# A change to a kernel

A Trainium2 kernel in raw Bass. Each change is traced through the code before it is run; then its result is given, and at the end why.

## The inputs

The reference program's inputs, by name, type and shape:

~~~text
x: float32 [64, 64, 1024]
cond_512: float32 [64, 128]
L0_cond_weights: float32 [4, 64, 64, 3]
L0_cond_biases: float32 [4, 64]
L0_cond_mod_w: float32 [4, 64, 128]
L0_cond_mod_b: float32 [4, 64]
L1_cond_weights: float32 [4, 64, 64, 3]
L1_cond_biases: float32 [4, 64]
L1_cond_mod_w: float32 [4, 64, 128]
L1_cond_mod_b: float32 [4, 64]
L2_cond_weights: float32 [4, 64, 64, 3]
L2_cond_biases: float32 [4, 64]
L2_cond_mod_w: float32 [4, 64, 128]
L2_cond_mod_b: float32 [4, 64]
L3_cond_weights: float32 [4, 64, 64, 3]
L3_cond_biases: float32 [4, 64]
L3_cond_mod_w: float32 [4, 64, 128]
L3_cond_mod_b: float32 [4, 64]
~~~

## The kernel

This version passes the check below. Parts that the changes do not touch are left out, as marked.

~~~python
from contextlib import ExitStack
import numpy as np
import concourse.bass as bass
from concourse import mybir
F32 = mybir.dt.float32
F32R = mybir.dt.float32r
ALU = mybir.AluOpType
ACT = mybir.ActivationFunctionType
IDENT = ACT.Identity
NB, C, L, SD = 64, 64, 1024, 128
NBLK, NLAY, K = 4, 4, 3
NL = NBLK * NLAY
SCALE = 1.0 / float(np.sqrt(C * K ** 2))
EPS = 1e-8
M = L // 2
XW = M + 1
ZPAD = 2
GS = 8
NG = NB // GS
NR = 3
QS = 4
STEPS = [(p % NG, p // NG) for p in range(NG * NBLK)]
NS = len(STEPS)
NN = NS * GS
# ... lines 25 to 30 stand in the diff
TAP_SUMS, FIRST_TAP_SUMS = 21, 4
FIRST = 32
# ... lines 33 to 43 left out
NY, NO, NS_ = 8, 3, 8
# ... lines 45 to 48 left out
LT = {2: 0, 0: 1, 3: 2}
NT = 7
BLUR_E, BLUR_O, BLUR_M, BLUR_SUM = 6.0, 15.0, 20.0, 32.0
KS = 10
PAIR = 2 * (NT + 1) * C
EVEN, ODD, CORR, NONE = slice(1, 8, 2), slice(2, 8, 2), 0, 9
ZP, OP, VG, EP = 0, 2, 4, 6
# ... lines 56 to 76 left out
def build(nc, x, ends, pack, taps, w3in, small, sets, out):
    ctx = ExitStack()
    with ctx:
        def sb(name, shape, dt=F32):
            return ctx.enter_context(nc.sbuf_tensor(name, shape, dt))
        def sem(name):
            return ctx.enter_context(nc.semaphore(name))
        ps = ctx.enter_context(nc.psum_tensor("ps", [128, 8, 512], F32))
# ... lines 85 to 94 left out
        w1h = sb("w1h", [128, NW, 4, C], F32R)
        w1l = sb("w1l", [128, NW, 4, C], F32R)
        w1d = sb("w1d", [128, NW, 4, C], F32R)
# ... lines 98 to 104 left out
        zh = [sb(f"zh{i}", [128, M + 4], F32R) for i in range(2)]
        zl = [sb(f"zl{i}", [128, M + 4], F32R) for i in range(2)]
        w3q = sb("w3q", [128, 2, QS, C])
        w3h = sb("w3h", [128, 2, QS, C], F32R)
        w3l = sb("w3l", [128, QS, C], F32R)
        vf = sb("vf", [128, 3, QS, C])
        vh = sb("vh", [128, 3, QS, C], F32R)
        vl = sb("vl", [128, 2, QS, C], F32R)
        v4 = sb("v4", [128, QS, C])
        kp = sb("kp", [128, KS, 2, C])
        gf = sb("gf", [128, NT, 2, C])
        gh = sb("gh", [128, 3, 2, NT + 1, C], F32R)
        gl = sb("gl", [128, 3, 2, NT + 1, C], F32R)
# ... lines 118 to 124 left out
        warm = sb("warm", [128, GS])
        eps = sb("eps", [128, 1])
        wts = sb("wts", [C, 3, C])
        LC = NLAY * C
# ... lines 129 to 131 left out
        wsq = xcols(0, LC * K)[0:C].rearrange("p (l t c) -> p l t c", l=NLAY, t=K)
        wsum = wsq[:, :, 0, :]
        ssq = xcols(LC * K, LC)[0:C].rearrange("p (l b) -> p l b", l=NLAY)
        sall, dall, var, tmp = (xcols(LC * K + (1 + i) * LC, LC).rearrange("p (l b) -> p l b", l=NLAY) for i in range(4))
# ... lines 136 to 142 left out
        w1T = pk[:, :, OFF_W1T:OFF_W2].rearrange("p k (t c) -> p k t c", t=K)
        w2f = pk[:, :, OFF_W2:OFF_WT].rearrange("p k (j c) -> p k j c", j=4)
        wT2 = pk[:, :, OFF_WT:OFF_W1N].rearrange("p k (l t c) -> p k l t c", l=3, t=K)
        wT = wT2[0:C]
# ... lines 147 to 149 left out
        ot = pk[:, :, OT:OT + NO * C].rearrange("p k (j c) -> p k j c", j=NO)
        st_ = pk[:, :, ST:ST + NSET].rearrange("p k (j c) -> p k j c", j=NS_)
# ... lines 152 to 164 stand in the diff
            "dve_set", "chp"]}
        s_pack = [sem(f"s_pack{k}") for k in range(NBLK)]
        s_taps = [sem(f"s_taps{k}") for k in range(NBLK)]
# ... lines 168 to 179 left out
        def v_at(n):
            if n in V_LATE or n in V_LATE.values():
                return (V_LATE[n] + V_LEAD) // QS if n in V_LATE else None
            q, i = divmod(n + V_LEAD, QS)
            return q if i == 0 and 0 <= q < NQ else None
        def g_at(n):
            if n in G_LATE or n in G_LATE.values():
                return (G_LATE[n] + G_LEAD) // QS if n in G_LATE else None
            q, i = divmod(n + G_LEAD, QS)
            return q if i == 0 and 0 <= q < NQ else None
        def flat(a):
            return a.rearrange("p i t c -> p (i t c)")
        def own(a, h):
            rows, slots = ((slice(0, C), slice(0, NT)), (slice(C, 128), slice(1, NT + 1)))[h % 2]
            return rows, a[rows, h % 3, :, slots, :].rearrange("p i t c -> p t i c")
        def landed(q):
            return 16 * (1 + 2 * q)
        def edge_at(n):
            for k in range(NBLK):
                i = n - k * NB - (EDGE_SLOT if k else FIRST_EDGES)
                if i in EDGE_STEPS:
                    return k, EDGE_STEPS.index(i)
# ... lines 202 to 241 left out
        def _(sp):
# ... lines 243 to 254 left out
            def store(n):
                p, use = pair_of(n)
                st, k, b, sl = where(n)
                if k < NBLK - 1:
                    sp.wait_ge(s["xnew"], n + 1)
                else:
                    sp.wait_ge(s["oed"], b + 1)
                if n == NN - 1:
                    sp.wait_ge(s["xlast"], 1)
                    sp.dma_start(out[b, :, 0:M // 2], X[:, sl, 0:M // 2]).then_inc(s["olast"], 16)
                    sp.wait_ge(s["xlast"], 2)
                    sp.dma_start(out[b, :, M // 2:XW], X[:, sl, M // 2:XW]).then_inc(s_out[p], 16)
                else:
                    sp.dma_start(out[b], X[:, sl, :]).then_inc(s_out[p], 16)
            def spread(q):
                for name, ready, of in (("ghd", "gsh", gh), ("gld", "gsl", gl)):
                    for h in ((2 * q, 2 * q + 1) if q else (1,)):
                        sp.wait_ge(s[ready], h)
                        a = flat(of[:, h % 3]).bitcast(F32)
                        if h % 2 == 0:
                            sp.dma_start(a[C:128, C:], a[0:C, 0:PAIR - C]).then_inc(s[name], 16)
# ... lines 276 to 280 left out
            sp.dma_start(pk[:, 0, OFF_W1T:OFF_W2], pack[0, :, OFF_W1T:OFF_W2]).then_inc(s["w1t"], 16)
            sp.dma_start(pk[0:C, 0, OFF_WT + K * C:OFF_W1N], taps[0, 0:C, K * C:OFF_W1N - OFF_WT]).then_inc(s["wa"], 16)
# ... lines 283 to 319 left out
        def _(pe):
            fl = ps[:, EP:EP + 2, :].rearrange("p k n -> p (k n)")
            def twice(at, n, a, b, first=True, last=True):
                for h in range(2):
                    m = pe.matmul(fl[h * C:(h + 1) * C, at:at + n], a, b, start=first, stop=last, skip_group_check=True)
                return m
            def setup(k, stage):
                if stage == STYLE:
# ... lines 328 to 332 left out
                    m.then_inc(s["Sp"], 1)
                elif stage == DEMOD:
                    pe.wait_ge(s["sq"], k + 1)
                    pe.wait_ge(s["ws"], k)
# ... lines 337 to 339 left out
                    m.then_inc(s["Dp"], 1)
                elif stage == BIAS_U:
                    pe.wait_ge(s["bv1"], k + 1)
                    pe.wait_ge(s["wts"], k + 1)
# ... lines 344 to 347 left out
                elif stage == BIAS_S:
# ... lines 349 to 351 left out
                    m = twice(4 * NB, NB, wts[:, LT[3], :], bv[:, 1, :])
                    m.then_inc(s["bp2"], 1)
            def first_style(l, bank):
                for h in range(2):
# ... lines 356 to 364 stand in the diff
            pe.wait_ge(s["c_small"], 16)
            first_style(2, ZP).then_inc(s["Sp2"], 1)
            idle_products(1)
            pe.wait_ge(s["wsq2"], 1)
            pe.wait_ge(s["sq2"], 1)
            for t in range(K):
                m = twice(512 + 2 * NB, NB, wsq[:, LT[2], t, :], ssq[:, 2, :], t == 0, t == K - 1)
            m.then_inc(s["Dp2"], 1)
            pe.wait_ge(s_pack[0], 16)
# ... lines 374 to 385 stand in the diff
                conv0_high(n)
                conv0_low(n)
            def conv0_high(n):
                k, o = where(n)[1], ps[:, ZP + n % 2, :]
                ah, al, h = w0h[:, k % NW], w0l[:, k % NW], xh[n % 3]
                pe.wait_ge(s["xhi"], n + 1)
                if n >= 2:
                    pe.wait_ge(s["zlo"], n - 1)
# ... lines 394 to 399 left out
            def conv0_low(n):
                k, o = where(n)[1], ps[:, ZP + n % 2, :]
                ah, l = w0h[:, k % NW], xl[n % 3]
                pe.wait_ge(s["xlo"], n + 1)
                for d in range(2):
                    m = add(o, ah[:, 2 * d:2 * d + 2, :], l[:, d:d + M], last=(d == 1))
                m.then_inc(s["conv0"], 1)
            def convg(n):
# ... lines 408 to 410 left out
                if n == NN - 1:
                    pe.wait_ge(s["zlo"], n + 1)
                    pe.wait_ge(s["xnew"], n - 1)
                    for part, name in ((0, "cglast"), (M // 2, "convg")):
                        for j, d in enumerate((1, 0, -1, -2)):
                            c, to = slice(ZPAD + d + part, ZPAD + d + part + M // 2), ps[:, EP if part else OP + b, part:part + M // 2]
                            add(to, h[:, 2 * j:2 * j + 2, :], zh[b][:, c], first=(j == 0))
                            add(to, h[:, 2 * j:2 * j + 2, :], zl[b][:, c])
                            m = add(to, l[:, 2 * j:2 * j + 2, :], zh[b][:, c], last=(j == 3))
                        m.then_inc(s[name], 1)
                    return
                pe.wait_ge(s["zlo"], n + 1)
                if n < 2:
                    pe.wait_ge(s[("gh0", "gh1")[n]], 2)
                elif i == 0 or n == 2:
                    pe.wait_ge(s["ghd"], landed(q))
                if n >= 2:
                    pe.wait_ge(s["xnew"], n - 1)
                for j, c in taps_at:
                    add(o, h[:, j:j + 2, :], zh[b][:, c], first=(j == 0))
                    add(o, h[:, j:j + 2, :], zl[b][:, c])
                if n < 2:
                    pe.wait_ge(s[("gl0", "gl1")[n]], 1)
                elif i == 0 or n == 2:
                    pe.wait_ge(s["gld"], landed(q))
                for j, c in taps_at:
                    m = add(o, l[:, j:j + 2, :], zh[b][:, c], last=(j == 6))
                m.then_inc(s["convg"], 1)
            def v_products(q):
                k = STEPS[q * QS // GS][1]
                wh, wl, wd, wdl = w2h[:, k % NW], w2l[:, k % NW], w2d[:, k % NW], w2dl[:, k % NW]
                a = ps[:, VG, :].rearrange("p (o s c) -> p o s c", o=2, s=QS)
                b = ps[:, VG + 1, 0:QS * C].rearrange("p (s c) -> p s c", s=QS)
                left, right = slice(0, 2), slice(2, 4)
                pe.wait_ge(s["w2hi"], k + 1)
                if q >= 1:
                    pe.wait_ge(s["kev"], q)
                    pe.wait_ge(s["w3h"], q + 1)
                else:
                    pe.wait_ge(s["w3ha"], 1)
                if q == 1:
                    pe.wait_ge(s["kevd"], 1)
# ... lines 453 to 457 left out
                if q:
                    pe.wait_ge(s["w3l"], q + 1)
                else:
                    pe.wait_ge(s["w3la"], 1)
                add(a[:, 0], wh[:, left, :], w3l[:, :, :])
                add(a[:, 1], wh[:, right, :], w3l[:, :, :])
                if q == 0:
                    pe.wait_ge(s["w3l"], 1)
# ... lines 466 to 469 left out
            def k_products(q):
# ... lines 471 to 490 left out
            def edge(k, stage):
# ... lines 492 to 515 left out
                elif stage == 2:
                    pe.wait_ge(s["ye"], k + 1)
                    pe.wait_ge(s_sets[k], 16)
                    if k < NBLK - 1:
                        pe.wait_ge(s["sq"], k + 2)
# ... lines 521 to 525 left out
                else:
# ... lines 527 to 530 left out
                    mm(at(EP + 1, RIGHT, 1, top), ot[:, k, 0, :], se[:, S_R2, :], True, False)
                    mm(at(EP + 1, LEFT, 1, low), ot[:, k, 1, :], se[:, S_L, :], False, True)
# ... lines 533 to 559 stand in the diff
                if n == FIRST_BIAS_U:
                    setup(0, BIAS_U)
                k, stage = edge_at(n)
                if k is not None and stage < 3:
# ... lines 564 to 578 stand in the diff
            act.dma_start(pk[0:C, 0, OFF_WT:OFF_WT + K * C], taps[0, 0:C, 0:K * C]).then_inc(s["wa2"], 16)
            act.dma_start(pk[:, 0, OFF_W2:OFF_WT], pack[0, :, OFF_W2:OFF_WT]).then_inc(s["w2f"], 16)
            fl = ps[:, EP:EP + 2, :].rearrange("p k n -> p (k n)")
            def squares(k):
                act.activation(wsq[:, 0:3], wT[:, k], ACT.Square)
                act.activation(wsq[:, 3], w1T[0:C, k], ACT.Square).then_inc(s["wsq"], 1)
            def w2hi(k):
                if k >= NW:
                    act.wait_ge(s["V"], (k - NW + 1) * NB // QS)
                act.activation(w2h[:, k % NW], w2f[:, k], ACT.Copy)
                act.activation(w2d[0:C, k % NW, 0:K], w2f[0:C, k, 0:K], ACT.Copy)
                act.activation(w2d[C:128, k % NW], w2f[0:C, k], ACT.Copy).then_inc(s["w2hi"], 1)
            def w0hi(k):
                if k >= NW:
                    act.wait_ge(s["conv0"], (k - NW + 1) * NB)
                act.activation(w0h[:, k % NW], w0f[:, k], ACT.Copy).then_inc(s["w0hi"], 1)
            def w1hi(k):
                if k >= NW:
                    act.wait_ge(s["K"], (k - NW + 1) * NB // QS)
                act.activation(w1h[0:C, k % NW, 0:K], w1T[0:C, k], ACT.Copy)
                act.activation(w1h[C:128, k % NW, 1:K + 1], w1T[C:128, k], ACT.Copy)
                act.activation(w1d[:, k % NW, 0:K], w1T[:, k], ACT.Copy).then_inc(s["w1hi"], 1)
            def root(l, count, at=slice(0, NB)):
                act.wait_ge(s["rcp"], count)
                act.activation(dall[:, l, at], tmp[:, l, at], ACT.Sqrt).then_inc(s["sqrt"], 1)
            def setup(k, stage):
                if stage == SQUARES:
                    act.wait_ge(s_pack[k], 16)
                    act.wait_ge(s_taps[k], 16)
                    act.wait_ge(s["Dp"], k)
# ... lines 609 to 615 left out
            def xhi(n):
                st, k, b, sl = where(n)
                act.wait_ge(s["S0"], k + 1)
                if k == 0:
                    p, use = pair_of(n)
                    act.wait_ge(s_in[p], 16 * use)
                else:
                    act.wait_ge(s["eap"], applied(st))
                if n >= 3:
                    act.wait_ge(s["conv0"], n - 2)
                act.activation(xh[n % 3][:, 0:XW], X[:, sl, :], ACT.Copy, scale=tab["S0"][:, k, b:b + 1]) \
                    .then_inc(s["xhi"], 1)
            def zhi(n):
# ... lines 629 to 645 left out
            def w3hi(q):
                act.wait_ge(s["w3q"], q + 1)
                if q >= 1:
                    act.wait_ge(s["V"], q)
                act.activation(w3h[:, :, :, :], w3q[:, :, :, :], ACT.Copy).then_inc(s["w3h"], 1)
            def vfull(q):
                act.wait_ge(s["V"], q + 1)
                if q >= 1:
                    act.wait_ge(s["vl"], q)
                pv = ps[:, VG:VG + 2, :].rearrange("p k (o s c) -> p (k o) s c", s=QS, c=C)[:, 0:3]
                for j in range(QS):
                    st, k, b, sl_ = where(q * QS + j)
                    ins = act.activation(vf[:, :, j, :], pv[:, :, j, :], ACT.Copy, scale=tab["E1"][:, k, b:b + 1])
                ins.then_inc(s["vf"], 1)
            def vhi(q):
                act.wait_ge(s["vf"], q + 1)
                if q >= 1:
                    act.wait_ge(s["K"], q)
                act.activation(vh[:, 0:2, :, :], vf[:, 0:2, :, :], ACT.Copy).then_inc(s["vh"], 1)
                act.activation(vh[0:C, 2, :, :], vf[0:C, 2, :, :], ACT.Copy).then_inc(s["vh2"], 1)
            def evict(q, j, part):
                st, k, b, sl_ = where(q * QS + j)
                rows, i = slice(j // 2 * C, (j // 2 + 1) * C), j % 2
                got = ps[:, VG:VG + 2, :].rearrange("p k (r s c) -> p (k r) s c", r=2, c=C)
                of, to = ((slice(0, C), EVEN), (slice(C, 128), slice(CORR, 8, 2)))[part]
                return act.activation(kp[rows, to, i, :], got[of, :, j, :], ACT.Copy, scale=tab["T1s"][of, k, b:b + 1])
            def kev(q, part):
                if part == 0:
                    act.wait_ge(s["K"], q + 1)
                    act.wait_ge(s["t1s"], STEPS[q * QS // GS][1] + 1)
                    if QS * q >= FIRST:
                        act.wait_ge(s["rest"], 1)
                    act.wait_ge(s["fir"], q)
                for j in range(QS):
                    ins = evict(q, j, part)
                if part == 1:
                    ins.then_inc(s["kev"], 1)
            def ghi(q):
                act.wait_ge(s["fir"], q + 1)
                act.activation(gf[:, 0:NT:NT - 1], kp[:, 1:8:6], ACT.Copy).then_inc(s["gfe"], 1)
                act.wait_ge(s["gfe"], q)
                for h in (2 * q, 2 * q + 1):
                    act.wait_ge(s["convg"], 2 * max(h - 2, 0))
# ... lines 689 to 695 stand in the diff
                act.wait_ge(s["fir"], 1)
                rows, dst = own(gh, 1)
                act.activation(dst, gf[rows], ACT.Copy).then_inc(s["gsh"], 1)
            def glo_copy(i):
                act.wait_ge(s["glf"], i + 1)
                act.activation(gl[C:128, 0, i, 1:NT + 1, :], gl[0:C, 0, i, 0:NT, :].bitcast(F32), ACT.Copy) \
                    .then_inc(s[("gl0", "gl1")[i]], 1)
            first = slice(0, FIRST)
            act.wait_ge(s["warm"], 1)
            act.activation(warm[:, :], warm[:, :], ACT.Sqrt)
            act.wait_ge(s["c_small"], 16)
            act.wait_ge(s["Sp2"], 1)
            act.activation(ssq[:, 2, :], ps[0:C, ZP, 2 * NB:3 * NB], ACT.Square, bias=vec[0:C, 2:3]).then_inc(s["sq2"], 1)
# ... lines 709 to 731 stand in the diff
            act.activation(tab["S0"][:, 0, :], sall[:, 0, :], ACT.Copy).then_inc(s["S0"], 1)
            xhi(0)
            act.wait_ge(s["vfa"], 1)
            act.activation(vh[:, 0:2, :, :], vf[:, 0:2, :, :], ACT.Copy).then_inc(s["vh"], 1)
            act.wait_ge(s["vf"], 1)
            act.activation(vh[0:C, 2, :, :], vf[0:C, 2, :, :], ACT.Copy).then_inc(s["vh2"], 1)
            root(slice(0, NLAY), 2, first)
            w3hi(1)
# ... lines 740 to 769 stand in the diff
                if n + 3 < NN:
# ... lines 771 to 784 stand in the diff
                    vhi(v_at(n - 1))
                k, stages = setup_at(n - 1)
# ... lines 787 to 792 left out
                if n == FIRST_VAR:
                    act.wait_ge(s["Dp"], 1)
                    act.activation(var[:, :, FIRST:], fl[:, 512:512 + LC].rearrange("p (l b) -> p l b", b=NB)[:, :, FIRST:], IDENT,
                                   bias=eps[:, 0:1], scale=SCALE * SCALE).then_inc(s["var0"], 1)
# ... lines 797 to 801 left out
        def _(dve):
            chain, scaled = [0], [0]
            def link(ins):
                chain[0] += 1
                ins.then_inc(s["dve_set"], 1)
                dve.wait_ge(s["dve_set"], chain[0])
# ... lines 808 to 810 left out
            def recip(l, count, at=slice(0, NB)):
                if count > NPART:
                    dve.wait_ge(s["var"], count - NPART)
# ... lines 814 to 822 left out
            def setup(k, stage):
# ... lines 824 to 830 left out
                    dve.tensor_tensor(wsum, wsum, wsq[:, :, 2, :], ALU.add).then_inc(s["ws"], 1)
# ... lines 832 to 834 left out
                    dve.tensor_tensor(ssq, sall[0:C], sall[0:C], ALU.mult).then_inc(s["sq"], 1)
# ... lines 836 to 858 left out
                elif stage == SPLIT_W:
# ... lines 860 to 864 left out
                    for h in range(2):
                        ins = dve.tensor_tensor(w2dl[h * C:(h + 1) * C, k % NW], w2f[0:C, k, 0:2], w2h[0:C, k % NW, 0:2].bitcast(F32),
                                                ALU.subtract)
                    ins.then_inc(s["wl"], 1)
                elif stage == SPLIT_1:
                    dve.wait_ge(s["w1hi"], k + 1)
                    hi, own = w1h[:, k % NW].bitcast(F32), w1d[:, k % NW].bitcast(F32)
# ... lines 872 to 874 left out
                    dve.tensor_tensor(w1d[0:C, k % NW, 3], w1T[0:C, k, 2], own[0:C, 2], ALU.subtract).then_inc(s["w1l"], 1)
# ... lines 876 to 892 left out
            def xlo(n):
                st, k, b, sl = where(n)
                dve.wait_ge(s["xhi"], n + 1)
                dve.scalar_tensor_tensor(xl[n % 3][:, 0:XW], X[:, sl, :], tab["S0"][:, k, b:b + 1],
                                         xh[n % 3][:, 0:XW].bitcast(F32), ALU.mult, ALU.subtract).then_inc(s["xlo"], 1)
            def zlo(n):
                st, k, b, sl = where(n)
                dve.wait_ge(s["zhi"], n + 1)
                dve.scalar_tensor_tensor(zl[n % 2][:, ZPAD:ZPAD + M], ps[:, ZP + n % 2, :], tab["bx"][:, k, b:b + 1],
                                         zh[n % 2][:, ZPAD:ZPAD + M].bitcast(F32), ALU.add, ALU.subtract) \
                    .then_inc(s["zlo"], 1)
            def xnew(n):
                st, k, b, sl = where(n)
                dve.wait_ge(s["convg"], n + 1)
                if k == NBLK - 1:
                    dve.wait_ge(s["xb"], b + 1)
                dve.scalar_tensor_tensor(X[:, sl, 0:M], ps[:, OP + n % 2, :], tab["D3"][:, k, b:b + 1], X[:, sl, 0:M],
                                         ALU.mult, ALU.add).then_inc(s["xnew"], 1)
# ... lines 911 to 919 left out
            def vlo(q):
                dve.wait_ge(s["vh2"], q + 1)
                dve.tensor_tensor(v4[C:128], vf[0:C, 2], vh[0:C, 2].bitcast(F32), ALU.subtract).then_inc(s["v4"], 1)
                dve.wait_ge(s["vh"], q + 1)
                dve.tensor_tensor(vl[:, :, :, :], vf[:, 0:2], vh[:, 0:2].bitcast(F32), ALU.subtract).then_inc(s["vlp"], 1)
                dve.wait_ge(s["v4"], q + 1)
                dve.tensor_tensor(vh[C:128, 2], v4[C:128], vf[C:128, 2], ALU.add).then_inc(s["vl"], 1)
            def step(ins):
                chain[0] += 1
                ins.then_inc(s["dve_set"], 1)
            def settle():
                dve.wait_ge(s["dve_set"], chain[0])
# ... lines 932 to 934 left out
            def fir_even(rows, i):
                step(dve.tensor_tensor(kp[rows, 1, i, :], kp[rows, 1, i, :], kp[rows, CORR, i, :], ALU.add))
                settle()
                step(dve.scalar_tensor_tensor(gf[rows, 1:5, i, :], kp[rows, 1:8:2, i, :], BLUR_O, kp[rows, 3:10:2, i, :],
                                              ALU.mult, ALU.add))
                step(dve.scalar_tensor_tensor(gf[rows, 5, i, :], kp[rows, 7, i, :], BLUR_O, kp[rows, 5, i, :], ALU.mult, ALU.add))
                settle()
                step(more(rows, i, slice(2, 5), slice(1, 6, 2), BLUR_O))
                settle()
                step(dve.tensor_tensor(gf[rows, 3:5, i, :], gf[rows, 3:5, i, :], kp[rows, 1:4:2, i, :], ALU.add))
            def fir_odd(rows, i):
                settle()
                step(more(rows, i, slice(1, 4), ODD, BLUR_E))
                settle()
# ... lines 949 to 960 stand in the diff
                    dve.wait_ge(s["convg"], 2 * max(h - 2, 0))
                    rows, dst = own(gl, h)
                    dve.tensor_tensor(dst, gf[rows], own(gh, h)[1].bitcast(F32), ALU.subtract).then_inc(s["gsl"], 1)
            def glo_first(i):
                dve.wait_ge(s[("gh0", "gh1")[i]], 1)
                dve.tensor_tensor(gl[0:C, 0, i, 0:NT, :], gf[0:C, :, i, :], gh[0:C, 0, i, 0:NT, :].bitcast(F32), ALU.subtract) \
                    .then_inc(s["glf"], 1)
            def glo_rest():
                dve.wait_ge(s["gsh"], 1)
                rows, dst = own(gl, 1)
                dve.tensor_tensor(dst, gf[rows], own(gh, 1)[1].bitcast(F32), ALU.subtract).then_inc(s["gsl"], 1)
# ... lines 972 to 998 left out
                dve.tensor_tensor(w3q[:, part, :, :], w, e, ALU.mult).then_inc(s[("w3qa", "w3q")[part]], 1)
            def w3first_low(part):
                hi = w3h[:, :, :, :].bitcast(F32)
                if part == 0:
                    dve.wait_ge(s["w3ha"], 1)
                    dve.tensor_tensor(w3l[:, :, :], w3q[:, 0], hi[:, 0], ALU.subtract).then_inc(s["w3la"], 1)
                    return
                dve.wait_ge(s["w3h"], 1)
                dve.tensor_tensor(w3h[C:128, 1], w3q[C:128, 1], hi[C:128, 1], ALU.subtract).then_inc(s["w3l"], 1)
            def vfirst():
                dve.wait_ge(s["V"], 1)
                pv = ps[:, VG:VG + 2, :].rearrange("p k (o s c) -> p (k o) s c", s=QS, c=C)
                for o, name in ((slice(0, 2), "vfa"), (slice(2, 3), "vf")):
                    e = tab["E1"][:, 0, 0:QS].unsqueeze(1).unsqueeze(3).broadcast_to([128, o.stop - o.start, QS, C])
                    dve.tensor_tensor(vf[:, o, :, :], pv[:, o], e, ALU.mult).then_inc(s[name], 1)
            def vfirst_low():
                dve.wait_ge(s["vh"], 1)
                dve.tensor_tensor(vl[:, :, :, :], vf[:, 0:2], vh[:, 0:2].bitcast(F32), ALU.subtract).then_inc(s["vlp"], 1)
                dve.wait_ge(s["vh2"], 1)
                dve.tensor_tensor(v4[C:128], vf[0:C, 2], vh[0:C, 2].bitcast(F32), ALU.subtract).then_inc(s["v4"], 1)
                dve.wait_ge(s["v4"], 1)
                dve.tensor_tensor(vh[C:128, 2], v4[C:128], vf[C:128, 2], ALU.add).then_inc(s["vl"], 1)
# ... lines 1021 to 1029 left out
            def first_rest():
# ... lines 1031 to 1035 left out
                first_scales(at).then_inc(s["rest"], 1)
                dve.wait_ge(s["rest"], 1)
            def evict_first(j):
                i, rows = j % 2, slice(j // 2 * C, (j // 2 + 1) * C)
                got = ps[C:128, VG:VG + 2, :].rearrange("p k (r s c) -> p (k r) s c", r=2, c=C)
                return dve.tensor_scalar(kp[rows, CORR:8:2, i, :], got[:, :, j, :], tab["T1s"][C:128, 0, j:j + 1], None, ALU.mult)
# ... lines 1042 to 1054 left out
            dve.wait_ge(s["Sp3"], 1)
# ... lines 1056 to 1059 left out
            link(dve.tensor_tensor(T0["E2"][:, first], sall[:, 3, first], dall[:, 2, first], ALU.mult))
            dve.wait_ge(s["w3in"], 16)
            w3first(0)
            dve.wait_ge(s["w2hi"], 1)
            dve.wait_ge(s["w2f"], 16)
# ... lines 1065 to 1079 stand in the diff
            first_pair(first).then_inc(s["t1s"], 1)
            first_scales(first).then_inc(s["bx0"], 1)
# ... lines 1082 to 1111 stand in the diff
                if due is None and n + 3 < NN:
                    xlo(n + 3)
                xnew(n - 1)
                if due is not None:
                    dve.wait_ge(s["kev"], due + 1)
                    dve.wait_ge(s["gsh"], 2 * due - 1)
                    fir_even(whole, both)
                if n + 1 < NN:
                    zlo(n + 1)
                if due is not None:
                    fir_odd(whole, both).then_inc(s["fir"], 1)
                    if n + 3 < NN:
# ... lines 1124 to 1131 stand in the diff
                        setup(*job)
                k, stages = setup_at(n)
                for stage in stages:
                    setup(k, stage)
                if n == FIRST_RECIP:
                    dve.wait_ge(s["var0"], 1)
# ... lines 1138 to 1146 left out
        def _(pool):
            counts, open_ = {"w3q": 1, "w3l": 1}, {}
            def sig(ins, name="chp", by=1):
                ins.then_inc(s[name], by)
                counts[name] = open_[name] = counts.get(name, 0) + by
            def fence():
                for name, n in open_.items():
                    pool.wait_ge(s[name], n)
                open_.clear()
            def link(ins):
                sig(ins)
                fence()
            def pads(a, cols):
                link(pool.memset(a[:, cols].bitcast(F32), 0.0))
            def w3s(q):
                st, k, b, sl = where(q * QS)
                if k >= 1:
                    pool.wait_ge(s["e2"], k)
                    pool.wait_ge(s["w3rest"], 16)
                pool.wait_ge(s["w3l"], q)
                if QS * q >= FIRST and k == 0:
                    pool.wait_ge(s["rest"], 1)
                e = tab["E2"][:, k, b:b + QS].unsqueeze(1).unsqueeze(3).broadcast_to([128, 2, QS, C])
                w = w3f[:, k, :, :].unsqueeze(2).broadcast_to([128, 2, QS, C])
                sig(pool.tensor_tensor(w3q[:, :, :, :], w, e, ALU.mult), "w3q")
            def w3lo(q):
                pool.wait_ge(s["w3h"], q + 1)
                fence()
                hi = w3h[:, :, :, :].bitcast(F32)
                link(pool.tensor_tensor(w3h[C:128, 1], w3q[C:128, 1], hi[C:128, 1], ALU.subtract))
                sig(pool.tensor_tensor(w3l[:, :, :], w3q[:, 0], hi[:, 0], ALU.subtract), "w3l")
            sig(pool.memset(warm[:, :], 0.0), "warm")
            for a in (w1h, w1l):
                link(pool.memset(a[0:C, :, K, :].bitcast(F32), 0.0))
# ... lines 1181 to 1197 stand in the diff
            link(pool.tensor_tensor(w2dl[0:C, 0], w2f[0:C, 0, 0:2], w2hi[:, 0:2], ALU.subtract))
# ... lines 1199 to 1223 stand in the diff
                if i == 0:
                    if k == 0:
                        pool.wait_ge(s["wb"], 32)
                        pool.wait_ge(s["coef"], 16)
                        pool.wait_ge(s["wa"], 16)
                    pool.wait_ge(s["w1l"], k + 1)
# ... lines 1230 to 1232 left out
                of = (slice(0, NY), slice(NY, NY + NO))[i]
# ... lines 1234 to 1241 left out
            def tap_sums(k):
                if k == 0:
                    pool.wait_ge(s["wa2"], 16)
                    pool.wait_ge(s["wa"], 16)
# ... lines 1246 to 1249 left out
                sig(pool.tensor_tensor(wts[:, :, :], wts[:, :, :], wT[:, k, :, 2, :], ALU.add), "wts")
# ... lines 1251 to 1325 left out
            def finish(n):
                st, k, b, sl = where(n)
                if n < NN - 1:
                    pool.wait_ge(s["xnew"], n + 1)
# ... lines 1330 to 1332 left out
                fence()
                at, to = X[C:128, sl, 0:M:M - 1], X[0:C, sl, 1:M + 1:M - 1]
                sig(pool.tensor_tensor(at, at, ev[C:128], ALU.add))
                sig(pool.tensor_tensor(to, to, ev[0:C], ALU.add), "oed")
# ... lines 1337 to 1346 stand in the diff
                if i == GATHER and st >= 1 and STEPS[st - 1][1] < NBLK - 1:
                    gather(st - 1)
                if ends_at(n) is not None:
# ... lines 1350 to 1415 left out
        for rows, slots in ((slice(0, C), (1, 0, None, 2, 1, 0, None, 2)), (slice(C, 128), (2, 1, 0, None, 0, None, 2, 1))):
# ... lines 1417 to 1428 left out
~~~

## The check

Each version is built for the chip and then run in the instruction-level simulator with its race detector on. The run must end, and the outputs must be finite and agree with the reference within bounds. A version can fail by a data race, a semaphore race, a deadlock, NaN or inf, wrong values, a read of memory that it has not written, or a refusal by the build. The simulator fills memory that was never written with NaN and refuses most reads of bytes that still belong to an earlier tile.

## Change 1, to the kernel above

~~~diff
--- before.py
+++ after.py
@@ -25,6 +25,7 @@
 NQ = NN // QS
 V_LEAD, G_LEAD = 7, 4
 V_LATE, G_LATE = {2: 1}, {1: 0}
+FIRST_GHI = 3
 NW = 2
 FIRST_EDGES, EDGE_SLOT, EDGE_STEPS = 16, 4, (0, 3, 5, 7)
 GATHER, APPLY = 1, 2
@@ -152,13 +153,13 @@
         s = {n: sem(f"s_{n}") for n in [
             "c_small", "w3in",
             "w2hi", "w0hi", "wl", "w2l", "w0l", "w1hi", "w1l", "S0", "t1s", "wsq", "w1t", "w2f", "wa2", "wa", "coef", "w0f", "wb", "w3rest",
-            "w1z", "w3qa", "w3ha", "w3la", "vfa", "kevd", "rest", "Sp3", "ws", "wts", "Sp", "sq", "Dp", "var", "rcp", "var0", "sqrt", "e2", "warm",
+            "w1z", "w1ha", "w3qa", "w3ha", "w3la", "vfa", "kevd", "rest", "Sp3", "ws", "wts", "Sp", "sq", "Dp", "var", "rcp", "var0", "sqrt", "e2", "warm",
             "Sp2", "sall3", "sall", "wsq2", "sq2", "Dp2", "ws0", "glf",
             "bv1", "bp1", "bv2", "bp2", "tabs",
             "z0", "bx0", "idle",
             "xhi", "xlo", "conv0", "zhi", "zlo", "convg", "cglast", "xnew", "xlast", "olast",
             "xb", "oed", "ety", "eto",
-            "w3q", "w3h", "w3l", "V", "vf", "vh", "vh2", "vlp", "v4", "vl", "K", "kev0", "kev", "fir0", "fir",
+            "w3q", "w3h", "w3l", "V", "vf", "vh", "vh2", "vlp", "v4", "vl", "K", "kev", "fir",
             "kz", "gfe", "gh0", "gh1", "gl0", "gl1", "gsh", "gsl", "ghd", "gld",
             "xend", "xr", "xg", "zE", "zv", "ze", "yE", "yv", "ye", "sE", "sv", "se", "oE", "ov", "en",
             "eap",
@@ -356,9 +357,9 @@
                     m = pe.matmul(ps[h * C:(h + 1) * C, bank, l * NB:(l + 1) * NB], mw2first if l == 2 else mwT[:, 0, l, :], styleT,
                                   start=True, stop=True, skip_group_check=True)
                 return m
-            def idle_products(count, of=1):
+            def idle_products(count):
                 for _ in range(count):
-                    pe.matmul(ps[:, OP + 1, 0:256], zl[of][:, ZPAD:ZPAD + 128], zl[of][:, ZPAD:ZPAD + 256], start=True, stop=True,
+                    pe.matmul(ps[:, OP + 1, 0:256], zl[1][:, ZPAD:ZPAD + 128], zl[1][:, ZPAD:ZPAD + 256], start=True, stop=True,
                               skip_group_check=True)
             pe.wait_ge(s["idle"], 1)
             idle_products(6)
@@ -374,12 +375,7 @@
             first_style(3, ZP + 1).then_inc(s["Sp3"], 1)
             first_style(1, EP)
             first_style(0, EP).then_inc(s["Sp"], 1)
-            idle_products(2)
-            pe.wait_ge(s["ws0"], 1)
-            pe.wait_ge(s["sq"], 1)
-            for l in (0, 1, 3):
-                m = twice(512 + l * NB, NB, wsum[:, 3 if l == 1 else LT[l], :], ssq[:, l, :])
-            m.then_inc(s["Dp"], 1)
+            idle_products(6)
             def add(out_ap, a, b, first=False, last=False):
                 return pe.matmul(out_ap, a, b, start=first, stop=last, skip_group_check=True)
             def conv0(n):
@@ -533,27 +529,30 @@
                     mm(at(EP + 1, RIGHT, 1, top), ot[:, k, 1, :], se[:, S_R1, :], False, True)
                     mm(at(EP + 1, RIGHT, 1, low), ot[:, k, 2, :], se[:, S_R, :], True, True).then_inc(s["oE"], 1)
             v_products(0)
-            idle_products(4)
+            pe.wait_ge(s["ws0"], 1)
+            pe.wait_ge(s["sq"], 1)
+            for l in (0, 1, 3):
+                m = twice(512 + l * NB, NB, wsum[:, 3 if l == 1 else LT[l], :], ssq[:, l, :])
+            m.then_inc(s["Dp"], 1)
+            idle_products(2)
             k_products(0)
             conv0(0)
             conv0_high(1)
-            idle_products(5)
+            idle_products(4)
             v_products(1)
-            idle_products(4)
+            idle_products(14)
             pe.wait_ge(s["z0"], 1)
             for n in range(NN):
                 if g_at(n) is not None and n not in G_LATE:
                     k_products(g_at(n))
                 if n == 0:
+                    conv0_low(1)
                     convg(0)
-                    conv0_low(1)
-                elif n == 1:
-                    conv0_high(2)
-                    idle_products(4, 0)
-                    convg(1)
-                    conv0_low(2)
+                    k_products(1)
                 elif n + 1 < NN:
                     conv0(n + 1)
+                if n in V_LATE:
+                    v_products(v_at(n))
                 k, stages = setup_at(n)
                 for stage in stages:
                     setup(k, stage)
@@ -564,15 +563,13 @@
                     edge(k, stage)
                     for job in behind(k, stage):
                         setup(*job)
-                if n > 1:
+                if n > 0:
                     convg(n)
                 if k is not None and stage == 3:
                     edge(k, stage)
                     for job in behind(k, stage):
                         setup(*job)
-                if n in G_LATE:
-                    k_products(g_at(n))
-                if v_at(n) is not None:
+                if v_at(n) is not None and n not in V_LATE:
                     v_products(v_at(n))
         @block.scalar
         def _(act):
@@ -689,7 +686,7 @@
                     rows, dst = own(gh, h)
                     act.activation(dst, gf[rows], ACT.Copy).then_inc(s["gsh"], 1)
             def ghi_first(i):
-                act.wait_ge(s[("fir0", "fir")[i]], 1)
+                act.wait_ge(s["fir"], 1)
                 for rows, to in ((slice(0, C), slice(0, NT)), (slice(C, 128), slice(1, NT + 1))):
                     act.activation(gh[rows, 0, i, to, :], gf[0:C, :, i, :], ACT.Copy).then_inc(s[("gh0", "gh1")[i]], 1)
             def ghi_rest():
@@ -709,23 +706,23 @@
             act.wait_ge(s["w2f"], 16)
             act.activation(w2h[:, 0], w2f[:, 0], ACT.Copy).then_inc(s["w2hi"], 1)
             act.wait_ge(s["w1t"], 16)
-            act.activation(wsq[:, 3], w1T[0:C, 0], ACT.Square)
-            act.wait_ge(s["wa"], 16)
-            act.activation(wsq[:, 1:3], wT[:, 0, 1:3], ACT.Square).then_inc(s["wsq"], 1)
+            act.wait_ge(s["w1z"], 1)
+            act.activation(w1h[0:C, 0, 0:K], w1T[0:C, 0], ACT.Copy)
+            act.activation(w1h[C:128, 0, 1:K + 1], w1T[C:128, 0], ACT.Copy).then_inc(s["w1ha"], 1)
             root(2, 1, first)
             act.wait_ge(s["sall3"], 1)
             act.activation(ssq[:, 3, :], ps[0:C, ZP + 1, 3 * NB:4 * NB], ACT.Square, bias=vec[0:C, 3:4])
             act.wait_ge(s["Sp"], 1)
             act.activation(ssq[:, 1, :], ps[0:C, EP, NB:2 * NB], ACT.Square, bias=vec[0:C, 1:2])
             act.activation(ssq[:, 0, :], ps[0:C, EP, 0:NB], ACT.Square, bias=vec[0:C, 0:1]).then_inc(s["sq"], 1)
-            act.wait_ge(s["w1z"], 1)
-            act.activation(w1h[0:C, 0, 0:K], w1T[0:C, 0], ACT.Copy)
+            act.activation(w1d[:, 0, 0:K], w1T[:, 0], ACT.Copy).then_inc(s["w1hi"], 1)
             act.wait_ge(s["w3qa"], 1)
             act.activation(w3h[:, 0], w3q[:, 0], ACT.Copy).then_inc(s["w3ha"], 1)
+            act.activation(wsq[:, 3], w1T[0:C, 0], ACT.Square)
             act.wait_ge(s["w3q"], 1)
             act.activation(w3h[:, 1], w3q[:, 1], ACT.Copy).then_inc(s["w3h"], 1)
-            act.activation(w1h[C:128, 0, 1:K + 1], w1T[C:128, 0], ACT.Copy)
-            act.activation(w1d[:, 0, 0:K], w1T[:, 0], ACT.Copy).then_inc(s["w1hi"], 1)
+            act.wait_ge(s["wa"], 16)
+            act.activation(wsq[:, 1:3], wT[:, 0, 1:3], ACT.Square).then_inc(s["wsq"], 1)
             act.wait_ge(s["w0f"], 16)
             w0hi(0)
             act.wait_ge(s["sall"], 1)
@@ -740,30 +737,26 @@
             xhi(1)
             act.wait_ge(s["K"], 1)
             act.wait_ge(s["t1s"], 1)
-            evict(0, 0, 0)
-            evict(0, 2, 0).then_inc(s["kev0"], 1)
-            evict(0, 1, 0)
-            evict(0, 3, 0)
-            act.wait_ge(s["kevd"], 1)
-            evict(0, 1, 1)
-            evict(0, 3, 1).then_inc(s["kev"], 1)
+            for j in range(QS):
+                ins = evict(0, j, 0)
+            ins.then_inc(s["kev"], 1)
             zhi(0)
+            vfull(1)
+            vhi(1)
+            xhi(2)
+            w3hi(2)
             act.wait_ge(s["z0"], 1)
             ghi_first(0)
-            xhi(2)
-            vfull(1)
+            zhi(1)
             glo_copy(0)
-            vhi(1)
-            zhi(1)
             ghi_first(1)
             ghi_rest()
+            xhi(3)
             glo_copy(1)
-            xhi(3)
+            kev(1, 0)
             zhi(2)
+            kev(1, 1)
             xhi(4)
-            kev(1, 0)
-            kev(1, 1)
-            w3hi(2)
             for n in range(2, NN):
                 if v_at(n + 1) is not None and n + 1 not in V_LATE:
                     w3hi(v_at(n + 1))
@@ -771,14 +764,16 @@
                     xhi(n + 3)
                 if g_at(n) is not None:
                     kev(g_at(n), 0)
-                if n - 1 in V_LATE:
-                    vfull(v_at(n - 1))
-                    vhi(v_at(n - 1))
+                if n == FIRST_GHI:
+                    ghi(g_at(n - 2))
                 if n + 1 < NN:
                     zhi(n + 1)
+                if n in V_LATE:
+                    vfull(v_at(n))
+                    vhi(v_at(n))
                 if g_at(n) is not None:
                     kev(g_at(n), 1)
-                if g_at(n - 2) is not None:
+                if g_at(n - 2) is not None and n != FIRST_GHI:
                     ghi(g_at(n - 2))
                 if v_at(n - 1) is not None and n - 1 not in V_LATE:
                     vfull(v_at(n - 1))
@@ -949,12 +944,11 @@
                 step(more(rows, i, slice(2, 5), ODD, BLUR_M))
                 settle()
                 return more(rows, i, slice(3, 6), ODD, BLUR_E)
-            def fir_first(i, name):
-                rows = slice(0, 128)
-                fir_even(rows, i)
-                step(dve.tensor_copy(gf[rows, 0:NT:NT - 1, i, :], kp[rows, 1:8:6, i, :]))
-                fir_odd(rows, i).then_inc(s[name], 1)
             whole, both = slice(0, 128), slice(0, 2)
+            def fir_first():
+                fir_even(whole, both)
+                step(dve.tensor_copy(gf[:, 0:NT:NT - 1, :, :], kp[:, 1:8:6, :, :]))
+                fir_odd(whole, both).then_inc(s["fir"], 1)
             def glo(q):
                 for h in (2 * q, 2 * q + 1):
                     dve.wait_ge(s["gsh"], h)
@@ -1065,15 +1059,16 @@
             dve.tensor_tensor(w2l[:, 0], w2f[:, 0], w2h[:, 0].bitcast(F32), ALU.subtract).then_inc(s["w2l"], 1)
             w3first(1)
             w3first_low(0)
+            w3first_low(1)
             dve.wait_ge(s["sq2"], 1)
             dve.tensor_tensor(sall[:, 2], ps[:, ZP, 2 * NB:3 * NB], vec[:, 2:3].broadcast_to([128, NB]), ALU.add)
             dve.wait_ge(s["sq"], 1)
             link(dve.tensor_tensor(sall[:, 0:2], fl[:, 0:2 * NB].rearrange("p (l b) -> p l b", l=2), bc(vec[:, 0:2], NB), ALU.add))
             dve.tensor_tensor(T0["E1"], sall[:, 2, :], sall[:, 1, :], ALU.mult).then_inc(s["sall"], 1)
-            w3first_low(1)
+            dve.wait_ge(s["sall"], 1)
+            vfirst()
             dve.wait_ge(s["Dp"], 1)
             first_var(slice(0, NLAY))
-            vfirst()
             recip(slice(0, NLAY), 2, first)
             vfirst_low()
             newton(slice(0, NLAY), 2, first)
@@ -1082,30 +1077,40 @@
             xlo(0)
             dve.wait_ge(s["t1s"], 1)
             dve.wait_ge(s["K"], 1)
-            step(evict_first(0))
-            evict_first(2).then_inc(s["kevd"], 1)
-            dve.wait_ge(s["kev0"], 1)
+            for j in range(QS):
+                ins = evict_first(j)
+            ins.then_inc(s["kevd"], 1)
+            dve.wait_ge(s["kev"], 1)
             dve.wait_ge(s["kz"], 1)
             dve.wait_ge(s["kevd"], 1)
-            settle()
-            fir_first(slice(0, 1), "fir0")
+            fir_first()
+            xlo(1)
             zlo(0)
             glo_first(0)
-            xlo(1)
-            dve.wait_ge(s["kev"], 1)
-            fir_first(slice(1, 2), "fir")
+            vlo(1)
             zlo(1)
             glo_first(1)
-            vlo(1)
             xlo(2)
             glo_rest()
             step(dve.tensor_copy(T0["D3"][:, first], dall[:, 3, first]))
-            xlo(3)
             settle()
             xnew(0)
+            xlo(3)
             zlo(2)
+            xnew(1)
+            dve.wait_ge(s["kev"], 2)
+            dve.wait_ge(s["gsh"], 1)
+            fir_even(whole, both)
+            zlo(3)
+            fir_odd(whole, both).then_inc(s["fir"], 1)
             xlo(4)
-            for n in range(2, NN):
+            vlo(2)
+            glo(1)
+            xlo(5)
+            xnew(2)
+            zlo(4)
+            xlo(6)
+            for n in range(4, NN):
                 due = g_at(n - 1)
                 if v_at(n - 2) is not None and n - 2 not in V_LATE:
                     vlo(v_at(n - 2))
@@ -1124,8 +1129,6 @@
                         xlo(n + 3)
                 if g_at(n - 2) is not None:
                     glo(g_at(n - 2))
-                if n - 1 in V_LATE:
-                    vlo(v_at(n - 1))
                 if edge_at(n)[0] is not None:
                     edge(*edge_at(n))
                     for job in behind(*edge_at(n)):
@@ -1181,17 +1184,24 @@
                 link(pool.memset(a[C:128, :, 0, :].bitcast(F32), 0.0))
             sig(pool.memset(w1d[C:128, :, K, :].bitcast(F32), 0.0), "w1z")
             fence()
+            for a in (zh[0], zh[1], zl[0], zl[1]):
+                for cols in (slice(0, ZPAD), slice(ZPAD + M, ZPAD + M + 2)):
+                    pads(a, cols)
+            fence()
             pool.wait_ge(s["wa2"], 16)
             sig(pool.tensor_tensor(wsq[:, LT[2]], wT[:, 0, LT[2]], wT[:, 0, LT[2]], ALU.mult), "wsq2")
             fence()
+            link(pool.memset(gh[0:C, :, :, NT, :].bitcast(F32), 0.0))
+            link(pool.memset(gh[C:128, :, :, 0, :].bitcast(F32), 0.0))
             pool.wait_ge(s["w2f"], 16)
             sig(pool.tensor_copy(w2d[0:C, 0, 0:K], w2f[0:C, 0, 0:K]))
             sig(pool.tensor_copy(w2d[C:128, 0], w2f[0:C, 0]))
+            pool.wait_ge(s["w1ha"], 1)
+            pool.wait_ge(s["w1t"], 16)
             fence()
-            pool.wait_ge(s["wsq"], 1)
-            link(pool.tensor_tensor(wsum[:, 1:NLAY], wsq[:, 1:NLAY, 0, :], wsq[:, 1:NLAY, 1, :], ALU.add))
-            sig(pool.tensor_tensor(wsum[:, 1:NLAY], wsum[:, 1:NLAY], wsq[:, 1:NLAY, 2, :], ALU.add), "ws0")
-            fence()
+            hi, own = w1h[:, 0].bitcast(F32), w1d[:, 0].bitcast(F32)
+            link(pool.tensor_tensor(w1l[0:C, 0, 0:K], w1T[0:C, 0], hi[0:C, 0:K], ALU.subtract))
+            link(pool.tensor_tensor(w1l[C:128, 0, 1:K + 1], w1T[C:128, 0], hi[C:128, 1:K + 1], ALU.subtract))
             pool.wait_ge(s["w2hi"], 1)
             w2hi = w2h[0:C, 0].bitcast(F32)
             link(pool.tensor_tensor(w2d[0:C, 0, 3], w2f[0:C, 0, 2], w2hi[:, 2], ALU.subtract))
@@ -1199,25 +1209,20 @@
             sig(pool.tensor_tensor(w2dl[C:128, 0], w2f[0:C, 0, 0:2], w2hi[:, 0:2], ALU.subtract), "wl")
             fence()
             pool.wait_ge(s["w1hi"], 1)
-            pool.wait_ge(s["w1t"], 16)
-            hi, own = w1h[:, 0].bitcast(F32), w1d[:, 0].bitcast(F32)
-            link(pool.tensor_tensor(w1l[0:C, 0, 0:K], w1T[0:C, 0], hi[0:C, 0:K], ALU.subtract))
-            link(pool.tensor_tensor(w1l[C:128, 0, 1:K + 1], w1T[C:128, 0], hi[C:128, 1:K + 1], ALU.subtract))
-            w3s(1)
-            fence()
             link(pool.tensor_tensor(w1dl[:, 0], w1T[:, 0, 0:2], own[:, 0:2], ALU.subtract))
             sig(pool.tensor_tensor(w1d[0:C, 0, 3], w1T[0:C, 0, 2], own[0:C, 2], ALU.subtract), "w1l")
             fence()
+            pool.wait_ge(s["wsq"], 1)
+            link(pool.tensor_tensor(wsum[:, 1:NLAY], wsq[:, 1:NLAY, 0, :], wsq[:, 1:NLAY, 1, :], ALU.add))
+            sig(pool.tensor_tensor(wsum[:, 1:NLAY], wsum[:, 1:NLAY], wsq[:, 1:NLAY, 2, :], ALU.add), "ws0")
+            fence()
+            w3s(1)
             pool.wait_ge(s["w0hi"], 1)
             sig(pool.tensor_tensor(w0l[:, 0], w0f[:, 0], w0h[:, 0].bitcast(F32), ALU.subtract), "w0l")
             fence()
             sig(pool.memset(kp[:, NONE], 0.0), "kz")
-            for a in (zh[0], zh[1], zl[0], zl[1]):
-                for cols in (slice(0, ZPAD), slice(ZPAD + M, ZPAD + M + 2)):
-                    pads(a, cols)
-            for a in (gh, gl):
-                link(pool.memset(a[0:C, :, :, NT, :].bitcast(F32), 0.0))
-                link(pool.memset(a[C:128, :, :, 0, :].bitcast(F32), 0.0))
+            link(pool.memset(gl[0:C, :, :, NT, :].bitcast(F32), 0.0))
+            link(pool.memset(gl[C:128, :, :, 0, :].bitcast(F32), 0.0))
             sig(pool.memset(ye[0:C, Q_R1, :], 0.0), "z0")
             fence()
             def build(k, i):
@@ -1337,10 +1342,11 @@
                 fence()
             pool.wait_ge(s["K"], 1)
             w3lo(1)
-            pool.wait_ge(s["xlo"], 4)
+            w3s(2)
+            pool.wait_ge(s["zlo"], 2)
             for n in range(NN):
                 st, i = divmod(n, GS)
-                if v_at(n + 2) is not None:
+                if v_at(n + 2) is not None and n + 2 not in V_LATE:
                     w3s(v_at(n + 2))
                 for m in finished_at(n):
                     finish(m)
~~~

### Trace

1. Hunks in order.
- Constants: adds FIRST_GHI = 3.
- Semaphores: adds w1ha; drops kev0 and fir0.
- PE: idle_products reads only zl[1]; Dp (bank EP+1) moves behind v_products(0); idle counts change; conv0_low(1) opens n=0; k_products(1) follows convg(0); v_products(2) precedes convg(2).
- ACT: w1h, w1d and wsq reordered; the first four part-0 evictions merge under kev; vfull(1), vhi(1), w3hi(2) and kev(1) move; ghi(1) moves earlier within n=3 and vfull(2) to n=2.
- DVE: one fir_first; vfirst before first_var; evict_first for four j; trips 2 and 3 written out, loop from 4.
- Pool: pads, gh memsets and w1l earlier, ws0 later, w3s(2) before the loop, pacing on zlo 2.

2. Helper values. `if n in V_LATE or n in V_LATE.values()` gives v_at(1)=None, v_at(2)=(1+7)//4=2, v_at(5)=3. Likewise g_at(0)=None, g_at(1)=1, g_at(4)=2. So q=1 of K runs only by the explicit `k_products(1)`, and q=2 of V only by `if n in V_LATE` at n=2. The end of the trip excludes V_LATE. No product is doubled or lost.

3. Start-up cycle? ACT reaches w1ha with w1t and w1z, both available without ACT's later work. Pool then writes w1l and w2dl (wl). ACT passes root(2,1), sq, w1hi, w3ha, w3h, wsq. w3ha needs w3qa and w3h needs w3q, both incremented by DVE before `w3first_low(0)` and `w3first_low(1)`. DVE passes both, reaches sall, and vfirst waits `V` 1. PE's printed needs for v_products(0) are w2hi, w3ha, w3la, w3h-derived w3l 1; none comes from DVE after vfirst. Lines 453 to 457 are left out; the expected wl and w2l are produced earlier too. Then PE needs ws0: Pool waits w1hi and wsq, both already on ACT's path. Dp releases first_var. No cycle.

4. Does early vfirst read E1 unsettled? `dve.wait_ge(s["sall"], 1)` stands between the write of T0["E1"] and vfirst, which the Trainium skill requires for same-engine read-after-write. ACT's vh waits vfa, its root waits rcp 2, and DVE issues recip before vfirst_low. Closed.

5. PSUM at Dp: might PE write EP+1 while DVE still reads Dp2 there? sq is incremented after root(2,1), which waits rcp 1, produced after that read; PE waits sq. The sall read is of bank EP. vfirst reads VG, idle products write OP+1.

6. Pool operands. w1l reads w1h after w1ha, incremented by the second of two ACT copies; ScalarE is strict FIFO by the Trainium skill's PSUM page. w1T is covered by w1t. w1dl and w1d slot 3 read w1d after w1hi. The pad memsets touch zl columns 0:2 and 514:516, while the idle products read 2:258. w3s(1) waits w3l 1, hence w3q's first value came earlier; the next fence waits w3q 2 and w0l. All operands are SBUF, as GpSimd needs.

7. First eviction. ACT writes kp slots 1,3,5,7 from PSUM partitions 0:64, DVE writes 0,2,4,6 from 64:128. Same banks, different quadrants, which the Trainium skill's PSUM page allows. DVE waits kev 1, kz 1 and kevd 1 before fir_first. Does kevd cover all four evictions although only the last increments? It sits on the last instruction of one DVE FIFO, the form SPLIT_W uses for wl. v_products(1) waits both kev 1 and kevd 1 before overwriting VG.

8. fir_first: slots 0 and 6 of gf come from the copy after fir_even's settles; fir_odd starts with settle and ends with fir 1. Both ghi_first calls wait fir 1. kev(1,0) waits fir 1 before kp is overwritten.

9. ACT blocks: vfull(1) waits V 2 and vl 1; vhi(1) waits vf 2; w3hi(2) waits w3q 3 and V 2. Pool issues w3s(2) after w3lo(1), whose waits are K 1 and w3h 2; w3hi(1) came earlier. w3lo(1) finished its use of w3q and w3h before w3s(2), because that waits w3l 2. Pool's zlo 2 wait stands after w3s(2), so it cannot hold w3hi(2). Closed.

10. Does idle_products(14) race zlo(1) on zl[1]? zlo(1) waits zhi 2, and zhi(1) needs conv0(1)'s result (its waits are in 629 to 645). conv0_low(1) is issued after the idles, and matmuls complete in program order. conv0_low(1) needs xlo 2, and DVE does xlo(1) before zlo(0). The old read of zl[0] is gone.

11. PE n=0, 1: convg(0) needs zlo 1, gh0 2, gl0 1. DVE glo_first(0) gives glf 1; ACT zhi(1) precedes glo_copy(0), and its conv0 2 comes before convg(0) on PE. k_products(1) needs q=1 V operands, from vlo(1), before zlo(1). ACT kev(1,0) then sees K 2. conv0(2) needs xhi 3, xlo 3, zlo 1, all issued before xnew(0) blocks. convg(1) needs gh1 2 and gl1 1, both before kev(1,0).

12. DVE written-out trips. xnew(0), xlo(3), zlo(2), xnew(1), kev 2, gsh 1, fir_even, zlo(3), fir 2. zhi(2) lies between the kev(1) parts, so zlo(2) is met. zhi(3), at ACT n=2, needs conv0 4, hence xhi(3) and xlo(3): present. It precedes vfull(2), so a late V cannot block fir 2. The gf rewrite follows gsh 1 and DVE's own glo reads.

13. ACT n=2: vfull(2) needs V 3 and vl 2. v_products(2) needs kev 2, w3h 3, and w3l 3 from w3lo(2), whose place in 1350 to 1415 is left out. Nothing printed between Pool's zlo 2 and that trip waits on convg(2). At n=3 ghi(1) needs fir 2 and convg 2, both reachable; gsh reaches 3. Slot 0 of gh is overwritten only after convg 2.

14. DVE then: xlo(4), vlo(2) after vh 3, glo(1) with gsh 2 and 3, xlo(5), xnew(2), zlo(4), xlo(6). zlo(4) needs conv0 5, hence xlo 5: already done by xlo(4). The loop at n=4 does xlo(7), xnew(3), zlo(5): every index once. due at n=5 is 2, needing kev 3 and gsh 3. Skipped trips 2 and 3 lose setup_at, edge_at and hidden n tests; the edges start at 16, setup_at's table is left out.

15. Middle and last trips: w3s(3) at Pool n=3, w3hi(3) at ACT n=4 with V 3, vlo(3) at DVE n=7, as the unchanged loops do. g_at(n-2) at n=3 is excluded from the later ghi, so ghi(1) runs once. n=255 keeps its cglast path.

16. Weighing. No printed line gives a fault. Residual risk: stages of setup_at at n=2 or 3 on DVE, the place of w3lo(2), and hidden users of the X scratch. The riskiest new access is zl[1] under fourteen idle products, closed by `conv0_low(1)` following them on PE. A pass is forecast.

Verdict before the run: it passes the check (chance of passing: 82 in 100).

### Result

The version failed with a semaphore race.

~~~text
SemaphoreRace: SP (I-90) increments semaphore 191:s_ghd from 16 to 32 and is not ordered after PE (I-1767)'s wait for it >= 16, which can be met by SP (I-82) (incremented it to 16) and also by this update: on hardware the wait may pass after either.
~~~

## Trying a fix

`spread` raises `s_ghd`: its `h = 1` DMA (likely SP I-82) brings 16, its `h = 2` DMA (likely I-90) brings 32. PE's wait for 16 is `landed(0)` in `convg(2)`. Within `spread`, the second DMA waits only for `gsh` 2. Before the change `ghi(1)` followed `zhi(4)`, whose `conv0(4)` PE issues after `convg(2)`. The added `if n == FIRST_GHI:` puts it before `zhi(4)`; `fir` 2, `zhi(3)` and `vfull(2)` need nothing past that wait, and `h = 2` waits for `convg` 0. SP also never waits for its first DMA. A repair can order the second increment after the wait or after the first increment. Waiting in `spread` keeps the early `ghi(1)`, and mends `gld` too, whose `glo(1)` now precedes `xnew(2)`.

~~~diff
--- before.py
+++ after.py
@@ -272,4 +272,6 @@
                     for h in ((2 * q, 2 * q + 1) if q else (1,)):
                         sp.wait_ge(s[ready], h)
+                        if h == 2:
+                            sp.wait_ge(s[name], landed(0))
                         a = flat(of[:, h % 3]).bitcast(F32)
                         if h % 2 == 0:
~~~

SP now waits for `ghd` 16, and likewise `gld` 16, before it issues the `h = 2` DMA, so both later increments follow those that PE's waits count. The waits need only DMAs that SP has already issued, so no new cycle arises. Later halves follow `zhi(7)`, past `convg(4)`'s wait. The remaining risk is a second race or a shifted left-out stage that this first message hid. Chance of passing: 80 in 100.

The patched version passed the check.

The pass confirms that ordering the `h = 2` copies after the first ones closes the reported race. It does not confirm the `gld` half alone, and the patched version was not run on a chip. It is a cure that keeps the early `ghi(1)` and gives up overlap between first and second copies. "SP also never waits" holds for the printed lines only. The places where SP calls `spread`, and the waits inside `zhi`, are left out, so the try infers that `h = 1` is issued before `h = 2` and that `zhi(4)` waits for `conv0(4)`. A wait for `convg` 3 before those copies would be another place, but it was not tried.

## Why change 1 failed

The rule: an increment that a wait for at least a count did not count, but by which it can also be met, is safe only when it is ordered after the wait or after the increments that the wait counted. Before the change, `zhi(4)`'s place ahead of `ghi(1)` supplied the first order; nothing printed supplied the second independently of that wait.

A chip could be harmed (not run): nothing printed in the failing version awaits the first copy's landing before the second is issued. The Trainium skill's DMA page says that two DMAs in flight on one semaphore can fill a count before the first has landed, so PE could read stale `gh`.

The trace in hindsight. No step visited `ghd` or `gld`. Step 13 came closest: it put ghi(1) at n=3, found "fir 2 and convg 2, both reachable", and then checked only the bytes: "Slot 0 of gh is overwritten only after convg 2". It did not ask who consumes `gsh` 2.

The printed `spread` shows it: `sp.wait_ge(s[ready], h)` and then `.then_inc(s[name], 16)` on the counter that convg(2) still awaits at `landed(q)`. Comparing ghi(1)'s place before and after zhi(4) would have shown the lost order.

Step 14 passed over the twin on `gld`. glo(1) used to follow xnew(2), whose `convg` 3 wait orders it after all of convg(2); now it precedes xnew(2). That race was not reported. The patched version covers it, because the added wait takes its semaphore from `name`. Step 16's "No printed line gives a fault" is therefore false.

To carry over. When a producer is moved earlier across a wait, follow its signal to every increment it releases, by a DMA or by an engine, and check that each lower wait on the same cumulative semaphore is still ordered before that increment, or that the increments which the wait counts are.
